# A change to a kernel

A Trainium2 kernel in raw Bass. Each change is traced through the code before it is run; then its result is given, and at the end why.

## The inputs

The reference program's inputs, by name, type and shape:

~~~text
x: float32 [3327, 128]
adj: float32 [3327, 3327]
L0_gnn_W: float32 [128, 128]
L0_gnn_b: float32 [128]
L1_gnn_Wq: float32 [1024, 128]
L1_gnn_Wk: float32 [1024, 128]
L1_gnn_Wv: float32 [1024, 128]
L1_gnn_Wo: float32 [128, 1024]
L2_gnn_W: float32 [128, 128]
L2_gnn_b: float32 [128]
L3_gnn_weight: float32 [128, 128]
L3_gnn_att_src: float32 [1, 128]
L3_gnn_att_dst: float32 [1, 128]
~~~

## The kernel

This version passes the check below. Parts that the changes do not touch are left out, as marked.

~~~python
from contextlib import ExitStack
import concourse.bass as bass
# ... lines 3 to 8 stand in the diff
P = 128
N = 3327
F = 128
BLOCKS = -(-N // P)
NP = BLOCKS * P
FULL = (BLOCKS - 1) * P
LAST = N - FULL
HALF = BLOCKS // 2
HEADS = 8
BATCHES = 128
QCOLS = HEADS * F
VG = HEADS + 1
SCALE = float(F) ** -0.5
EPS = 1e-5
BANK = 512
SPLITS = 2
# ... lines 25 to 28 left out
GROUPS = NP * P
VROWS = NP + 2
LOAD = 16
PART_BUFS = 3
NAT_BUFS = 4
TURN_BUFS = 3
EDGE_LOADS = 3
TILE_BUFS = 3
ACC_BUFS = 3
O_BUFS = 6
DEN_COLS = 6 * P
LEAK = 0.2
CHUNKS = ((24, 2), (0, 8), (8, 8), (16, 8))
ACROSS = 8
WIDTH = ACROSS * P
SHARE = WIDTH // 4
DVE_SLOTS = 2
ADJ_SLOTS = BLOCKS + 2
FEW_AT, KEYS_AT = 21, (13, 17)
# ... lines 48 to 53 stand in the diff
RING = 4
class Chain:
    def __init__(self, eng, sem):
        self.eng, self.sem, self.n = eng, sem, 0
# ... lines 58 to 61 left out
class Memory:
# ... lines 63 to 69 left out
    def sb(self, name, shape, dt=F32):
        return self.stack.enter_context(self.nc.sbuf_tensor(name, list(shape), dt))
    def sem(self, name):
        self.used.append(self.nc.alloc_semaphore(name))
        return self.used[-1]
    def sems(self, name, n):
        return [self.sem(f"{name}{k}") for k in range(n)]
def bcast(ap, n):
    p, a = ap.shape
    return ap.unsqueeze(2).to_broadcast([p, a, n])
def inverse_root(nc, link, root, tmp, value):
    v = nc.vector
    link(v.reciprocal(root, root))
    link(v.tensor_tensor(tmp, root, root, ALU.mult))
    link(v.tensor_tensor(tmp, tmp, value, ALU.mult))
    link(v.tensor_scalar(tmp, tmp, -0.5, 1.5, ALU.mult, ALU.add))
    link(v.tensor_tensor(root, root, tmp, ALU.mult))
class RowNorm:
# ... lines 88 to 90 left out
        self.var, self.rstd, self.tmp = (mem.sb(f"{name}_{x}", [P, BLOCKS]) for x in ("var", "rstd", "tmp"))
# ... lines 92 to 97 left out
    def moments_of(self, nc, link, x, t):
# ... lines 99 to 106 left out
        v.tensor_scalar(self.columns(self.var, t), var, EPS, None, ALU.add).then_inc(self.var_ready, 1)
    def root(self, nc, act, t):
        act.wait_ge(self.var_ready, t + 1)
        nc.scalar.activation(self.columns(self.rstd, t), self.columns(self.var, t), ACT.Sqrt).then_inc(self.root_ready, 1)
    def scale(self, nc, dve, link, x, t):
        dve.wait_ge(self.root_ready, t + 1)
        inverse_root(nc, link, self.columns(self.rstd, t), self.columns(self.tmp, t), self.columns(self.var, t))
        for i in self.blocks(t):
            ins = nc.vector.tensor_scalar(x[:, i, :], x[:, i, :], self.moments[:, i, 0:1], self.rstd[:, i:i + 1],
                                          ALU.subtract, ALU.mult)
        ins.then_inc(self.normed, 1)
class Layer:
    def __init__(self, mem, name):
        self.w = mem.sb(name + "w", [P, F])
# ... lines 121 to 159 stand in the diff
        def _(sp):
            def load(i):
                b = i % NAT_BUFS
                if i < BLOCKS - 1:
                    sp.dma_start(nat[b][:, 0:N], regular[i]).then_inc(loaded[b], LOAD)
                else:
# ... lines 166 to 246 stand in the diff
            pool.wait_ge(ident_made, 1)
            nc.gpsimd.affine_select(out=keep.ident[:, :], in_=keep.ident[:, :], compare_op=ALU.not_equal,
                                    fill=1.0, base=0, pattern=[[-1, P]],
                                    channel_multiplier=1).then_inc(ident_made, 1)
        @block.vector
# ... lines 252 to 302 stand in the diff
        x_bank = ps[:, BANK * ACC_BUFS:BANK * ACC_BUFS + 2 * P]
        w_sets = 3 * HEADS * P // BANK
        w_banks = 8 - ACC_BUFS - 1
        first_set = 2
        block = stack.enter_context(nc.Block())
        def w_bank(n):
            at = BANK * (ACC_BUFS + 1 + n % w_banks)
# ... lines 310 to 330 stand in the diff
                pe.wait_ge(norm.normed, t + 1)
                if t:
                    pe.wait_ge(x_copied, 2 * t)
                for b in range(2):
                    ins = nc.tensor.transpose(x_bank[:, P * b:P * (b + 1)], x[:, 2 * t + b, :], keep.ident[:, :])
# ... lines 336 to 350 stand in the diff
                    if n >= w_banks:
                        pe.wait_ge(w_copied, n - w_banks + 1)
                    for k in range(BANK // P):
                        of, h = divmod(n * BANK // P + k, HEADS)
                        ins = nc.tensor.transpose(w_bank(n)[:, P * k:P * (k + 1)], w[:, of, h, :], keep.ident[:, :])
                    ins.then_inc(w_turned, 1)
                if i % 2 and t >= 1:
                    turn_x(t - 1)
# ... lines 359 to 379 stand in the diff
                    nc.scalar.activation(proj.w_t[:, BANK * n:BANK * (n + 1)], w_bank(n), ACT.Copy).then_inc(w_copied, 1)
                if i % 2:
                    if t >= 1:
                        copy_x(t - 1)
                    norm.root(nc, act, t)
            copy_x(pairs - 1)
        @block.vector
# ... lines 387 to 407 stand in the diff
    x_t, w_t = proj.x_t, proj.w_t.rearrange("p (n h c) -> p n h c", n=3, h=HEADS)
    with ExitStack() as stack:
        mem = Memory(nc, stack)
# ... lines 411 to 413 left out
        v_rows = [mem.sb(f"v_rows{b}", [P, BANK, VG]) for b in range(2)]
        ones_set, padded = mem.sem("v_ones_set"), mem.sem("qkv_padded")
        projected, rounded, squared = mem.sem("qk_projected"), mem.sem("qk_rounded"), mem.sem("qk_squared")
        rested, normed = mem.sem("qk_rested"), mem.sem("qk_normed")
        stored = mem.sems("qk_stored", PART_BUFS)
        v_projected, v_copied, v_stored = mem.sem("v_projected"), mem.sem("v_copied"), mem.sems("v_stored", 2)
        ps = keep.ps
# ... lines 421 to 428 left out
        def part(b, s, odd):
            return parts[b][:, s, :, odd, :].bitcast(F32R)
        def v_bank(h, rows):
            at = BANK * (6 + h % 2)
# ... lines 433 to 439 left out
        def _(sp):
            for u in range(units):
                i, b = u // 2, u % PART_BUFS
                at = slice(rows * P * i, rows * P * (i + 1))
# ... lines 444 to 450 left out
                if g is not None:
                    begin, end = v_groups[g]
                    upper = min(P, -(-(P - begin // BLOCKS) // 16) * 16)
                    lower = (P - end // BLOCKS) // 16 * 16
# ... lines 455 to 538 left out
def row_max_phase(nc, keep, adj, k_parts, q_parts, top, k_rows):
    k_of, q_of = by_batch(k_parts), by_batch(q_parts)
    with ExitStack() as stack:
        mem = Memory(nc, stack)
        nat = mem.sb("max_nat", [P, NP])
        k_tile = [k_rows[b][0:KROWS, :] for b in range(2)]
        q_tile = [mem.sb(f"max_q{b}", [KROWS, P]) for b in range(2)]
        junk = [mem.sb(f"max_junk{b}", [P, BANK]) for b in range(2)]
        segs = [mem.sb(f"max_segs{b}", [P, 8]) for b in range(2)]
        row_top = top.rearrange("p (i d) -> p i d", d=BATCHES)
        padded, loaded = mem.sem("max_padded"), mem.sems("max_loaded", 2)
# ... lines 550 to 552 left out
        ps = keep.ps
        pairs = BATCHES // 2
# ... lines 555 to 599 left out
        def _(dve):
# ... lines 601 to 628 left out
            v.tensor_copy(top[:, 0:N], ps[:, 0:N]).then_inc(top_copied, 1)
            v.memset(top[:, N:NP], 0.0)
def bound_phase(nc, keep, q_norms, k_norms, top, flag, ring, k_tile):
    with ExitStack() as stack:
        mem = Memory(nc, stack)
        q_len, k_len = mem.sb("b_q_len", [P, N]), mem.sb("b_k_len", [P, N])
        k_top, small = mem.sb("b_k_top", [P, 1]), mem.sb("b_small", [P, 2])
        most, all_most = mem.sb("b_most", [P, 2]), mem.sb("b_all_most", [P, 2])
        k_loaded, q_loaded = mem.sem("b_k_loaded"), mem.sem("b_q_loaded")
        squared, rooted = mem.sem("b_squared"), mem.sem("b_rooted")
        mosts, most_known, chain = mem.sem("b_mosts"), mem.sem("b_most_known"), mem.sem("b_chain")
        block = stack.enter_context(nc.Block())
        @block.sync
        def _(sp):
            sp.dma_start(k_len[:, :], k_norms[0:BATCHES * N].rearrange("(d n) -> d n", n=N)).then_inc(k_loaded, LOAD)
            sp.dma_start(q_len[:, :], q_norms[0:BATCHES * N].rearrange("(d n) -> d n", n=N)).then_inc(q_loaded, LOAD)
            for j in range(BLOCKS):
                ring.load(sp, 0, j, True)
        @block.vector
        def _(dve):
# ... lines 649 to 655 stand in the diff
            v.tensor_scalar(q_len[:, :], q_len[:, :], k_top[:, 0:1], None, ALU.mult).then_inc(squared, 1)
            dve.wait_ge(rooted, 1)
            v.reduce_max(most[:, 0:1], q_len[:, :], AX.X).then_inc(mosts, 1)
            link(v.tensor_scalar(top[:, 0:N], q_len[:, :], ROUND, HIGH / SCALE, ALU.mult, ALU.subtract))
# ... lines 660 to 666 stand in the diff
        def _(act):
            act.wait_ge(squared, 1)
            nc.scalar.activation(q_len[:, :], q_len[:, :], ACT.Sqrt).then_inc(rooted, 1)
        @block.gpsimd
        def _(pool):
# ... lines 672 to 674 left out
            pool.wait_ge(mosts, 2)
            nc.gpsimd.partition_all_reduce(all_most[:, :], most[:, :], P, bass.bass_isa.ReduceOp.max).then_inc(most_known, 1)
def shift_phase(nc, keep, top, q_shift):
    with ExitStack() as stack:
        mem = Memory(nc, stack)
        part = [mem.sb(f"s_part{s}", [P, NP]) for s in range(SPLITS)]
        rounded, rested, stored = mem.sem("s_rounded"), mem.sem("s_rested"), mem.sem("s_stored")
        block = stack.enter_context(nc.Block())
        @block.sync
        def _(sp):
            sp.wait_ge(rounded, 1)
            sp.dma_start(q_shift[0], part[0][:, :]).then_inc(stored, LOAD)
# ... lines 687 to 698 left out
class AdjRing:
    def __init__(self, mem, adj_t, factors):
        self.adj_t, self.factors = adj_t, factors
        self.tile = mem.sb("adj_ring", [P, ADJ_SLOTS * WIDTH])
        self.loaded = mem.sems("adj_ring_loaded", BLOCKS)
        self.keys = [self.tile[:, WIDTH * at:WIDTH * at + NP] for at in KEYS_AT]
    def block(self, c, j):
        width = CHUNKS[c][1] * P
        at = WIDTH * ((BLOCKS * (c - 1) + j) % ADJ_SLOTS) if c else WIDTH * FEW_AT + width * j
        return self.tile[:, at:at + width]
    def load(self, sp, c, j, factored):
        first, nb = CHUNKS[c]
        of = self.adj_t[first:first + nb, :, j, :]
        if factored and j in POOL_BLOCKS:
            of = self.factors[first:first + nb, :, POOL_BLOCKS.index(j), :]
        sp.dma_start(self.block(c, j).rearrange("p (i q) -> p i q", q=P), of.rearrange("i p q -> p i q")
                     ).then_inc(self.loaded[j], LOAD)
# ... lines 716 to 754 left out
        mem = Memory(nc, stack)
# ... lines 756 to 760 left out
        loaded = [mem.sems(f"{name}loaded{b}_", 2) for b in range(2)]
        v_loaded, cleared = mem.sems(name + "v_loaded", 2), mem.sem(name + "cleared")
        scores_ready = mem.sems(name + "scores_ready", 2)
        added, sums_exped, scores_exped, multiplied, batch_summed = (mem.sem(name + x) for x in (
            "added", "sums_exped", "scores_exped", "multiplied", "batch_summed"))
        warm = mem.sb(name + "warm", [P, 1])
        acc_read, stored = mem.sem(name + "acc_read"), mem.sems(name + "stored", 2)
        ps = keep.ps
# ... lines 769 to 772 left out
        acc = [ps[:, BANK * (6 + b):BANK * (6 + b) + SHARE] for b in range(2)]
# ... lines 774 to 794 left out
            def load(c, d, b):
                at, half = CHUNKS[c][0] * P, WIDTH // 2
                for (row, bank), sem in zip(halves_of_rows, loaded[b]):
                    if many(c) == 1:
                        first = at + (half if bank else 0)
                        given = [(d, k_tile[b], q_tile[b][:, :], slice(first, first + half))]
                    else:
                        given = [(4 * d + (2 if bank else 0) + n, keys[b][n], q_tile[b][:, SHARE * n:SHARE * (n + 1)],
                                  slice(at, at + SHARE)) for n in range(2)]
                    for batch, k_to, q_to, cols in given:
                        width = cols.stop - cols.start
                        load_k(sp, k_to, row, k_of[batch], sem)
                        load_q(sp, q_to, row, width, q_of[batch, :, cols], sem)
                        sp.dma_start(q_to[row + KROWS:row + SCORE_ROWS, 0:width], shift_of[batch, :, cols]
                                     ).then_inc(sem, LOAD)
# ... lines 810 to 827 left out
            def store(c, ready, d, b):
                sp.wait_ge(acc_read, ready)
                for g in range(4):
                    batch, at = (d, CHUNKS[c][0] * P + SHARE * g) if many(c) == 1 else (4 * d + g, CHUNKS[c][0] * P)
                    sp.dma_start(o_of[batch, :, at:at + SHARE], o_tile[b][32 * g:32 * g + VG, :]).then_inc(stored[b], LOAD)
# ... lines 833 to 939 left out
            def turn(pair, before, several, behind):
                unit = pair * 2
                for k in range(units):
                    for u in score_at[k]:
                        if u < units:
                            scores(u, several, unit, pair, before is not None)
                        elif behind is not None:
                            scores(u, behind, unit, pair, before is not None)
                    for u in weigh_at[k]:
                        if u >= 0:
                            weigh(u, several, unit, pair)
                        elif before is not None:
                            weigh(u, before, unit, pair)
# ... lines 953 to 1027 left out
        self.w, self.w_t = mem.sb("e_w", [P, F]), mem.sb("e_w_t", [P, F])
# ... lines 1029 to 1032 left out
        self.nat = [mem.sb(f"e_nat{b}", [P, NP]) for b in range(EDGE_LOADS)]
        self.w_loaded, self.loaded = mem.sem("e_w_loaded"), mem.sems("e_loaded", EDGE_LOADS)
    def load(self, sp, adj, i):
        b = i % EDGE_LOADS
        if i < BLOCKS - 1:
            sp.dma_start(self.nat[b][:, 0:N], adj[P * i:P * (i + 1)]).then_inc(self.loaded[b], LOAD)
        else:
            sp.dma_start(self.nat[b][0:112, 0:N], adj[FULL:FULL + 112]).then_inc(self.loaded[b], LOAD)
            sp.dma_start(self.nat[b][112:LAST, 0:N], adj[FULL + 112:N]).then_inc(self.loaded[b], LOAD)
# ... lines 1042 to 1044 left out
    pairs = BLOCKS // 2
    with ExitStack() as stack:
        mem = Memory(nc, stack)
        w = mem.sb("wo", [P, P, HEADS])
        w_t = mem.sb("wo_t", [P, HEADS, F])
# ... lines 1050 to 1052 left out
        x_t = [mem.sb(f"o_x_t{b}", [P, 2 * P]) for b in range(2)]
        norm = RowNorm(mem, "wo", 2)
        w_loaded, w_turned, w_copied = mem.sem("wo_loaded"), mem.sem("wo_turned"), mem.sem("wo_copied")
        loaded = mem.sems("o_loaded", O_BUFS)
        inverted, scaled, turned, copied, projected, added = (mem.sem("o_" + n) for n in (
            "inverted", "scaled", "turned", "copied", "projected", "added"))
        x_turned, x_copied, xw_done, z_ready = (mem.sem("o_" + n) for n in ("x_turned", "x_copied", "xw_done", "z_ready"))
        chain = mem.sem("wo_chain")
        ps = keep.ps
# ... lines 1062 to 1085 left out
            def project(t):
                pe.wait_ge(x_copied, t + 1)
                if t:
                    pe.wait_ge(z_ready, t)
                else:
                    pe.wait_ge(second.w_loaded, LOAD)
                for b in range(2):
                    ins = nc.tensor.matmul(xw_bank[:, F * b:F * (b + 1)], x_t[t % 2][:, P * b:P * (b + 1)],
                                           second.w[:, :], start=True, stop=True)
                ins.then_inc(xw_done, 1)
# ... lines 1096 to 1154 left out
            def scale_z(t):
                dve.wait_ge(xw_done, t + 1)
                v.tensor_tensor(second.z[:, 2 * t:2 * t + 2, :], xw_bank.rearrange("p (i f) -> p i f", f=F),
                                bcast(keep.deg2[:, 2 * t:2 * t + 2], F), ALU.mult).then_inc(z_ready, 1)
# ... lines 1159 to 1178 left out
    x, deg, bias = keep.x, keep.deg2, keep.bias2
    pairs = BLOCKS // 2
    with ExitStack() as stack:
        mem = Memory(nc, stack)
        tmp = [mem.sb(f"g2tmp{b}", [P, F]) for b in range(2)]
        x_t = [mem.sb(f"g2x_t{b}", [P, 2 * P]) for b in range(2)]
        by_src = [mem.sb(f"g2by_src{b}", [P, 2, F]) for b in range(2)]
        norm = RowNorm(mem, "g2", 2)
        acc_ready, added, scaled, done = (mem.sem("g2" + n) for n in ("acc_ready", "added", "scaled", "done"))
        att_set, w_turned, w_copied, by_dst_done, by_dst_copied = (mem.sem("g2" + n) for n in (
            "att_set", "w_turned", "w_copied", "by_dst_done", "by_dst_copied"))
        x_turned, x_copied, h_done, h_copied, by_src_set, src_summed = (mem.sem("g2" + n) for n in (
            "x_turned", "x_copied", "h_done", "h_copied", "by_src_set", "src_summed"))
        chain = mem.sem("g2chain")
        ps = keep.ps
        acc = [ps[:, BANK * b:BANK * b + F] for b in range(ACC_BUFS)]
        x_bank, h_bank, dst_bank = (ps[:, BANK * b:BANK * b + 2 * P] for b in (ACC_BUFS, ACC_BUFS + 1, ACC_BUFS + 2))
        w_bank = ps[:, BANK * 7:BANK * 7 + P]
# ... lines 1197 to 1214 left out
            def project(t):
                pe.wait_ge(x_copied, t + 1)
                if t:
                    pe.wait_ge(h_copied, 2 * t)
                for b in range(2):
                    nc.tensor.matmul(h_bank[:, F * b:F * (b + 1)], x_t[t % 2][:, P * b:P * (b + 1)], edge.w_t[:, :],
                                     start=True, stop=True)
                nc.tensor.matmul(dst_bank, edge.by_dst[:, :], x_t[t % 2][:, :], start=True, stop=True).then_inc(h_done, 1)
# ... lines 1223 to 1304 left out
def edge_phase(nc, keep, adj, out, edge):
    x, h, dst, src, nat = keep.x, edge.h, edge.dst, edge.src, edge.nat
    with ExitStack() as stack:
        mem = Memory(nc, stack)
# ... lines 1309 to 1312 left out
        both = [mem.sb(f"e_both{b}", [P, NP]) for b in range(2)]
# ... lines 1314 to 1319 left out
        padded, chain, src_ready = mem.sem("e_padded"), mem.sem("e_chain"), mem.sem("e_src_ready")
        cut, exped, tau_ready, both_ready, rest_added = (mem.sem("e_" + s) for s in (
            "cut", "exped", "tau_ready", "both_ready", "rest_added"))
        summed, weighed = mem.sem("e_summed"), mem.sem("e_weighed")
        z_copied, z_turned, den_copied, den_turned, den_read, joined = (mem.sem("e_" + s) for s in (
            "z_copied", "z_turned", "den_copied", "den_turned", "den_read", "joined"))
        out_stored = mem.sem("e_out_stored")
        ps = keep.ps
        half = 4 * BANK
# ... lines 1329 to 1398 left out
        def _(dve):
            v = nc.vector
            link = Chain(dve, chain)
# ... lines 1402 to 1424 left out
            v.tensor_copy(z_t[:, half:NP], ps[:, half:NP]).then_inc(z_copied, 1)
            dve.wait_ge(den_turned, 1)
            turned = ps[:, NP:8 * BANK].rearrange("p (k c) -> p c k", c=P)[:, 0:P:32, :]
            v.reciprocal(den[:, 0:4 * DEN_COLS // P].rearrange("p (g k) -> p g k", g=4), turned).then_inc(den_read, 1)
            v.reciprocal(den[:, 4 * DEN_COLS // P:BLOCKS], ps[:, NP + 1:NP + 1 + rest // P]).then_inc(den_read, 1)
            dve.wait_ge(den_read, 2)
            for t in range(2):
                dve.wait_ge(z_turned, min(-(-(norm.blocks(t)[-1] + 1) // 4) * 4, BLOCKS))
                for i in norm.blocks(t):
                    v.scalar_tensor_tensor(out=x[:, i, :], in0=ps[:, P * i:P * (i + 1)], scalar=den[:, i:i + 1],
                                           in1=x[:, i, :], op0=ALU.mult, op1=ALU.add).then_inc(joined, 1)
                dve.wait_ge(joined, norm.blocks(t)[-1] + 1)
# ... lines 1437 to 1439 left out
            norm.scale(nc, dve, link, x, 1)
class Kept:
    def __init__(self, mem):
        self.ps = mem.stack.enter_context(mem.nc.psum_tensor("ps", [P, 8 * BANK], F32))
        self.x = mem.sb("x", [P, BLOCKS, F])
        self.ident = mem.sb("ident", [P, P])
# ... lines 1446 to 1452 stand in the diff
        return nc.dram_tensor(name, shape, dt).ap()
    adj_t = scratch("adj_t", (BLOCKS, P, BLOCKS, P))
    q_parts, k_parts = scratch("q_parts", (PARTS, GROUPS)), scratch("k_parts", (PARTS, GROUPS))
    q_norms, k_norms = scratch("q_norms", (GROUPS,)), scratch("k_norms", (GROUPS,))
    q_shift = scratch("q_shift", (SPLITS, BATCHES, NP))
    factors = scratch("factors", (BLOCKS, P, len(POOL_BLOCKS), P))
    v_ext, o_rows = scratch("v_ext", (2 * P, VROWS, VG)), scratch("o_rows", (VG, GROUPS))
    with ExitStack() as stack:
        keep = Kept(Memory(nc, stack))
        with ExitStack() as begin:
# ... lines 1463 to 1470 stand in the diff
            ring = AdjRing(mem, adj_t, factors)
            k_tile = [mem.sb(f"a_k{b}", [P, NP]) for b in range(2)]
            with ExitStack() as bound_stack:
                mem = Memory(nc, bound_stack)
                top = mem.sb("top", [P, NP])
                flag = mem.sb("flag", [P, 1], mybir.dt.int32)
# ... lines 1477 to 1508 left out
~~~

## The check

Each version is built for the chip and then run in the instruction-level simulator with its race detector on. The run must end, and the outputs must be finite and agree with the reference within bounds. A version can fail by a data race, a semaphore race, a deadlock, NaN or inf, wrong values, a read of memory that it has not written, or a refusal by the build. The simulator fills memory that was never written with NaN and refuses most reads of bytes that still belong to an earlier tile.

## Change 1, to the kernel above

~~~diff
--- before.py
+++ after.py
@@ -3,6 +3,7 @@
 from concourse import mybir
 F32 = mybir.dt.float32
 F32R = mybir.dt.float32r
+I32 = mybir.dt.int32
 ALU = mybir.AluOpType
 ACT = mybir.ActivationFunctionType
 AX = mybir.AxisListType
@@ -48,6 +49,9 @@
 VALUES_FROM, KEYS_FROM = 13, 24
 FINISH_AT = 9
 HIGH, BOUND, ADJ_BOUND = 30.0, 40.0, 5.0
+ROOT_GUESS, ROOT_STEPS = 1597463007.0, 3
+LOW_BLOCKS = 12
+X_AT = 2
 ROUND = 1.0001
 POOL_BLOCKS = (0, 3, 6, 9, 13, 16, 19, 22)
 SETS = ((1, 2), (4, 5), (7, 8), (10, 11, 12), (14, 15), (17, 18), (20, 21), (23, 24, 25))
@@ -121,39 +125,50 @@
         self.z = mem.sb(name + "z", [P, BLOCKS, F])
         self.tile = [mem.sb(f"{name}tile{b}", [P, BLOCKS, P]) for b in range(TILE_BUFS)]
         self.w_loaded, self.loaded = mem.sem(name + "w_loaded"), mem.sems(name + "loaded", TILE_BUFS)
-    def load(self, sp, adj_t, i):
+    def load(self, sp, adj_t, i, begin=0):
         b = i % TILE_BUFS
-        sp.dma_start(self.tile[b][:, :, :].rearrange("p j q -> p (j q)"), adj_t[i].rearrange("p j q -> p (j q)")
-                     ).then_inc(self.loaded[b], LOAD)
+        sp.dma_start(self.tile[b][:, begin:BLOCKS, :].rearrange("p j q -> p (j q)"),
+                     adj_t[i][:, begin:BLOCKS, :].rearrange("p j q -> p (j q)")).then_inc(self.loaded[b], LOAD)
 class Projection:
     def __init__(self, mem):
         self.x_t = mem.sb("qkv_x_t", [P, NP])
         self.x_two = mem.sb("qkv_x_two", [P, BLOCKS // 2, 2, P])
         self.w_t = mem.sb("wqkv_t", [P, 3 * HEADS * P])
-def adjacency_phase(nc, keep, x_in, w0, b0, b2, att_src, att_dst, adj, adj_t, o_rows, layer, proj):
+def adjacency_phase(nc, keep, x_in, w0, b0, b2, att_src, att_dst, adj, adj_t, factors, o_rows, layer, proj):
     regular = adj[0:FULL].rearrange("(i p) m -> i p m", p=P)
     flat_t = adj_t.rearrange("i p j q -> i p (j q)")
     with ExitStack() as stack:
         mem = Memory(nc, stack)
         nat = [mem.sb(f"nat{b}", [P, NP]) for b in range(NAT_BUFS)]
-        tr = [mem.sb(f"tr{b}", [P, NP]) for b in range(TURN_BUFS)]
+        tr = [mem.sb(f"tr{b}", [P, BLOCKS, P]) for b in range(TURN_BUFS)]
+        factor = [mem.sb(f"g0factor{b}", [P, len(POOL_BLOCKS), P]) for b in range(TURN_BUFS)]
+        low = [mem.sb(f"g0low{b}", [P, F]) for b in range(2)]
         x_t, w_t = proj.x_t, proj.w_t[:, 0:F]
+        junk = proj.x_two[:, :, :, :].rearrange("p t k r -> p (t k r)")
         tail = mem.sb("o_tail", [VG, P])
-        positive, floor, tmp = (mem.sb("row_" + x, [P, BLOCKS]) for x in ("positive", "floor", "tmp"))
+        positive, floor, root, tmp = (mem.sb("row_" + x, [P, BLOCKS]) for x in ("positive", "floor", "root", "tmp"))
         zeroed, ident_made, x_loaded, kept_loaded = (mem.sem(x) for x in ("zeroed", "ident_made", "x_loaded", "kept_loaded"))
-        bias_loaded, x_turned, x_copied = mem.sem("bias_loaded"), mem.sem("g0x_turned"), mem.sem("g0x_copied")
-        projected, biased = mem.sem("g0projected"), mem.sem("g0biased")
-        degrees, roots = mem.sem("degrees"), mem.sem("roots")
+        bias_loaded, w_turned, w_copied = mem.sem("bias_loaded"), mem.sem("g0w_turned"), mem.sem("g0w_copied")
+        z_ready, acc_ready, added, joined = (mem.sem("g0" + n) for n in ("z_ready", "low_ready", "low_added", "low_joined"))
         loaded = mem.sems("adj_loaded", NAT_BUFS)
-        padded, last_zeroed, summed = mem.sem("adj_padded"), mem.sem("adj_last_zeroed"), mem.sem("adj_summed")
+        padded, last_zeroed = mem.sem("adj_padded"), mem.sem("adj_last_zeroed")
+        summed, squared = mem.sem("adj_summed"), mem.sem("adj_squared")
         turned, copied = mem.sems("half_turned", 2), mem.sems("half_copied", 2)
-        stored = mem.sems("adj_stored", TURN_BUFS)
+        made = mem.sem("g0made")
+        stored, kept = mem.sems("adj_stored", TURN_BUFS), mem.sems("g0kept", TURN_BUFS)
         chain = mem.sem("adj_chain")
         ps = keep.ps
-        w_bank = ps[:, 7 * BANK:7 * BANK + F]
+        halves = ((0, LOW_BLOCKS, 0), (LOW_BLOCKS, BLOCKS, 3 * BANK))
+        w_bank = ps[:, 7 * BANK + P:7 * BANK + P + F]
+        acc = ps[:, 7 * BANK:7 * BANK + F]
         last = (BLOCKS - 1) % NAT_BUFS
-        half = 4 * BANK
+        per = len(POOL_BLOCKS) // 2
         block = stack.enter_context(nc.Block())
+        def bank(h):
+            begin, end, at = halves[h]
+            return ps[:, at:at + P * (end - begin)]
+        def step(i):
+            return i if i < X_AT else i + 2
         def loads_of(i):
             return (i // NAT_BUFS + 1 + (i == BLOCKS - 1)) * LOAD
         @block.sync
@@ -166,81 +181,122 @@
                     sp.wait_ge(last_zeroed, 1)
                     sp.dma_start(nat[b][0:112, 0:N], adj[FULL:FULL + 112]).then_inc(loaded[b], LOAD)
                     sp.dma_start(nat[b][112:LAST, 0:N], adj[FULL + 112:N]).then_inc(loaded[b], LOAD)
-            def load_setup():
+            def load_x():
                 sp.wait_ge(zeroed, 2)
+                sp.dma_start(layer.w[:, :], w0).then_inc(layer.w_loaded, LOAD)
                 sp.dma_start(keep.x[:, 0:BLOCKS - 1, :], x_in[0:FULL].rearrange("(i p) f -> p i f", p=P)
                              ).then_inc(x_loaded, LOAD)
                 sp.dma_start(keep.x[0:LAST, BLOCKS - 1, :], x_in[FULL:N]).then_inc(x_loaded, LOAD)
-                sp.dma_start(layer.w[:, :], w0).then_inc(layer.w_loaded, LOAD)
                 sp.dma_start(keep.bias0[:, :], b0.partition_broadcast(P)).then_inc(bias_loaded, LOAD)
+            def load_kept():
                 sp.dma_start(keep.bias2[:, :], b2.partition_broadcast(P)).then_inc(kept_loaded, LOAD)
                 sp.dma_start(keep.att_src[:, :], att_src[0].partition_broadcast(P)).then_inc(kept_loaded, LOAD)
                 sp.dma_start(keep.att_dst[:, :], att_dst.rearrange("a f -> f a")).then_inc(kept_loaded, LOAD)
                 sp.dma_start(o_rows[:, N * P:NP * P], tail[:, :]).then_inc(kept_loaded, LOAD)
+            def keep_factors(i):
+                sp.wait_ge(made, 2 * i + 2)
+                sp.dma_start(factors[i], factor[i % TURN_BUFS][:, :, :]).then_inc(kept[i % TURN_BUFS], LOAD)
             for i in range(NAT_BUFS):
+                if i == X_AT:
+                    load_x()
                 load(i)
             for i in range(BLOCKS):
                 if i == BLOCKS - NAT_BUFS:
-                    load_setup()
+                    load_kept()
                 if i + NAT_BUFS < BLOCKS:
-                    sp.wait_ge(turned[1], i + 1)
+                    sp.wait_ge(turned[1], step(i) + 1)
                     sp.wait_ge(summed, i + 1)
+                    sp.wait_ge(squared, i + 1)
                     load(i + NAT_BUFS)
                 for h in range(2):
-                    sp.wait_ge(copied[h], i + 1)
-                sp.dma_start(flat_t[i], tr[i % TURN_BUFS][:, :]).then_inc(stored[i % TURN_BUFS], LOAD)
+                    sp.wait_ge(copied[h], step(i) + 1)
+                sp.dma_start(flat_t[i], tr[i % TURN_BUFS][:, :, :].rearrange("p j q -> p (j q)")
+                             ).then_inc(stored[i % TURN_BUFS], LOAD)
+                if i:
+                    keep_factors(i - 1)
+            keep_factors(BLOCKS - 1)
             sp.wait_ge(kept_loaded, 4 * LOAD)
-            sp.wait_ge(stored[0], LOAD)
-            layer.load(sp, adj_t, 0)
-            sp.wait_ge(stored[1], LOAD)
-            layer.load(sp, adj_t, 1)
-            sp.wait_ge(stored[2], LOAD)
-            layer.load(sp, adj_t, 2)
+            for i in range(TILE_BUFS):
+                sp.wait_ge(stored[i], LOAD)
+                layer.load(sp, adj_t, i, i + 1)
             for b in range(TURN_BUFS):
                 sp.wait_ge(stored[b], LOAD * len(range(b, BLOCKS, TURN_BUFS)))
+                sp.wait_ge(kept[b], LOAD * len(range(b, BLOCKS, TURN_BUFS)))
         @block.tensor
         def _(pe):
+            def turn(s, h, of):
+                begin, end, at = halves[h]
+                if s:
+                    pe.wait_ge(copied[h], s)
+                for j in range(begin, end):
+                    ins = nc.tensor.transpose(ps[:, at + P * (j - begin):at + P * (j - begin + 1)], of(j), keep.ident[:, :])
+                ins.then_inc(turned[h], 1)
+            def project(s, h):
+                begin, end, at = halves[h]
+                pe.wait_ge(copied[h], s)
+                for j in range(begin, end):
+                    ins = nc.tensor.matmul(ps[:, at + P * (j - begin):at + P * (j - begin + 1)], x_t[:, P * j:P * (j + 1)],
+                                           w_t, start=True, stop=True)
+                ins.then_inc(turned[h], 1)
+            def lower(i):
+                for h in range(2):
+                    pe.wait_ge(copied[h], step(i) + 1)
+                pe.wait_ge(z_ready, i + 1)
+                if i:
+                    pe.wait_ge(added, i)
+                for j in range(i + 1):
+                    ins = nc.tensor.matmul(acc, tr[i % TURN_BUFS][:, j, :], layer.z[:, j, :],
+                                           start=j == 0, stop=j == i)
+                ins.then_inc(acc_ready, 1)
             pe.wait_ge(ident_made, 2)
             pe.wait_ge(padded, NAT_BUFS)
             for i in range(BLOCKS):
                 b = i % NAT_BUFS
+                if i == X_AT:
+                    pe.wait_ge(layer.w_loaded, LOAD)
+                    nc.tensor.transpose(w_bank, layer.w[:, :], keep.ident[:, :]).then_inc(w_turned, 1)
+                    pe.wait_ge(x_loaded, 2 * LOAD)
+                    for h in range(2):
+                        turn(X_AT, h, lambda j: keep.x[:, j, :])
+                    pe.wait_ge(w_copied, 1)
+                    for h in range(2):
+                        project(X_AT + 1, h)
                 pe.wait_ge(loaded[b], loads_of(i))
                 for h in range(2):
-                    if i:
-                        pe.wait_ge(copied[h], i)
-                    for j in range(HALF * h, HALF * (h + 1)):
-                        col = half * h + P * (j - HALF * h)
-                        ins = nc.tensor.transpose(ps[:, col:col + P], nat[b][:, P * j:P * (j + 1)], keep.ident[:, :])
-                    ins.then_inc(turned[h], 1)
-            pe.wait_ge(x_loaded, 2 * LOAD)
-            pe.wait_ge(layer.w_loaded, LOAD)
-            pe.wait_ge(copied[0], BLOCKS)
-            pe.wait_ge(copied[1], BLOCKS)
-            for i in range(BLOCKS):
-                if i == HALF:
-                    nc.tensor.transpose(w_bank, layer.w[:, :], keep.ident[:, :]).then_inc(x_turned, 1)
-                ins = nc.tensor.transpose(ps[:, P * i:P * (i + 1)], keep.x[:, i, :], keep.ident[:, :])
-            ins.then_inc(x_turned, 1)
-            pe.wait_ge(x_copied, 3)
-            for i in range(BLOCKS):
-                ins = nc.tensor.matmul(ps[:, P * i:P * (i + 1)], x_t[:, P * i:P * (i + 1)], w_t, start=True, stop=True)
-            ins.then_inc(projected, 1)
+                    turn(step(i), h, lambda j: nat[b][:, P * j:P * (j + 1)])
+                if i == X_AT:
+                    for n in range(X_AT - 1):
+                        lower(n)
+                if i >= X_AT:
+                    lower(i - 1)
+            lower(BLOCKS - 1)
         @block.scalar
         def _(act):
             for i in range(BLOCKS):
                 b = i % TURN_BUFS
+                if i == X_AT:
+                    for h, (begin, end, at) in enumerate(halves):
+                        act.wait_ge(turned[h], X_AT + 1)
+                        nc.scalar.activation(x_t[:, P * begin:P * end], bank(h), ACT.Copy).then_inc(copied[h], 1)
+                act.wait_ge(loaded[i % NAT_BUFS], loads_of(i))
+                if i:
+                    act.wait_ge(squared, i)
+                nc.scalar.activation(junk[:, 0:N], nat[i % NAT_BUFS][:, 0:N], ACT.Square,
+                                     accum_out=keep.squares[:, i:i + 1]).then_inc(squared, 1)
                 if i >= TURN_BUFS:
                     act.wait_ge(stored[b], i // TURN_BUFS * LOAD)
+                    act.wait_ge(acc_ready, i - TURN_BUFS + 1)
+                for h, (begin, end, at) in enumerate(halves):
+                    act.wait_ge(turned[h], step(i) + 1)
+                    nc.scalar.activation(tr[b][:, begin:end, :].rearrange("p j q -> p (j q)"), bank(h), ACT.Copy
+                                         ).then_inc(copied[h], 1)
+                if i >= TURN_BUFS:
+                    act.wait_ge(kept[b], i // TURN_BUFS * LOAD)
                 for h in range(2):
-                    act.wait_ge(turned[h], i + 1)
-                    nc.scalar.activation(tr[b][:, HALF * P * h:HALF * P * (h + 1)], ps[:, half * h:half * h + HALF * P],
-                                         ACT.Copy).then_inc(copied[h], 1)
-            act.wait_ge(x_turned, 2)
-            nc.scalar.activation(x_t[:, 0:half], ps[:, 0:half], ACT.Copy).then_inc(x_copied, 1)
-            act.wait_ge(degrees, 1)
-            nc.scalar.activation(keep.deg2[:, :], keep.rowsum[:, :], ACT.Sqrt).then_inc(roots, 1)
-            act.wait_ge(degrees, 2)
-            nc.scalar.activation(keep.deg0[:, :], floor[:, :], ACT.Sqrt).then_inc(roots, 1)
+                    of = POOL_BLOCKS[per * h]
+                    act.wait_ge(copied[h], step(i) + 1)
+                    nc.scalar.activation(factor[b][:, per * h:per * (h + 1), :], tr[b][:, of:of + 3 * per - 2:3, :],
+                                         ACT.Exp, scale=2.0).then_inc(made, 1)
         @block.gpsimd
         def _(pool):
             nc.gpsimd.memset(keep.ident[:, :], 0.0).then_inc(ident_made, 1)
@@ -252,51 +308,81 @@
         def _(dve):
             v = nc.vector
             link = Chain(dve, chain)
+            def column(tile, i):
+                return tile[:, i:i + 1]
+            def sum_row(i):
+                b = i % NAT_BUFS
+                dve.wait_ge(loaded[b], loads_of(i))
+                v.reduce_sum(column(keep.rowsum, i), nat[b][:, 0:N], AX.X).then_inc(summed, 1)
+                dve.wait_ge(summed, i + 1)
+                link(v.tensor_scalar(column(keep.rowsum, i), column(keep.rowsum, i), 1.0, None, ALU.add))
+            def degree(i):
+                value, y, t = column(floor, i), column(root, i), column(tmp, i)
+                v.tensor_scalar(column(positive, i), column(keep.rowsum, i), 0.0, None, ALU.is_gt)
+                link(v.tensor_scalar(value, column(keep.rowsum, i), 1e-30, None, ALU.max))
+                link(v.tensor_scalar(y.bitcast(I32), value.bitcast(I32), -0.5, ROOT_GUESS, ALU.mult, ALU.add))
+                for n in range(ROOT_STEPS):
+                    link(v.scalar_tensor_tensor(out=t, in0=y, scalar=y, in1=value, op0=ALU.mult, op1=ALU.mult))
+                    link(v.tensor_scalar(t, t, -0.5, 1.5, ALU.mult, ALU.add))
+                    if n + 1 < ROOT_STEPS:
+                        link(v.tensor_tensor(y, y, t, ALU.mult))
+                    else:
+                        link(v.scalar_tensor_tensor(out=column(keep.deg0, i), in0=y, scalar=t, in1=column(positive, i),
+                                                    op0=ALU.mult, op1=ALU.mult))
+            def scale_z(i):
+                v.tensor_scalar(layer.z[:, i, :], layer.z[:, i, :], column(keep.deg0, i), None, ALU.mult
+                                ).then_inc(z_ready, 1)
+            def join(i):
+                dve.wait_ge(acc_ready, i + 1)
+                dve.wait_ge(z_ready, i + 1)
+                if i >= 2:
+                    dve.wait_ge(joined, i - 1)
+                v.tensor_tensor(low[i % 2][:, :], acc, layer.z[:, i, :], ALU.add).then_inc(added, 1)
+                dve.wait_ge(added, i + 1)
+                v.scalar_tensor_tensor(out=keep.x[:, i, :], in0=low[i % 2][:, :], scalar=column(keep.deg0, i),
+                                       in1=keep.x[:, i, :], op0=ALU.mult, op1=ALU.add).then_inc(joined, 1)
             v.memset(keep.x[96:P, BLOCKS - 1, :], 0.0).then_inc(zeroed, 1)
             v.memset(tail[:, :], 1.0).then_inc(zeroed, 1)
             v.memset(keep.ones[:, :], 1.0)
             for b in range(NAT_BUFS):
                 v.memset(nat[b][:, N:NP], 0.0).then_inc(padded, 1)
-            dve.wait_ge(padded, NAT_BUFS)
             for i in range(BLOCKS):
-                b = i % NAT_BUFS
-                dve.wait_ge(loaded[b], loads_of(i))
-                v.reduce_sum(keep.rowsum[:, i:i + 1], nat[b][:, 0:N], AX.X)
-                v.tensor_reduce(keep.absmax[:, i:i + 1], nat[b][:, 0:N], axis=AX.X, op=ALU.max,
-                                apply_absolute_value=True).then_inc(summed, 1)
+                if i > X_AT:
+                    join(i - X_AT - 1)
+                sum_row(i)
+                degree(i)
+                if i == X_AT - 1:
+                    dve.wait_ge(w_turned, 1)
+                    v.tensor_copy(w_t, w_bank).then_inc(w_copied, 1)
+                    dve.wait_ge(bias_loaded, LOAD)
+                    for h, (begin, end, at) in enumerate(halves):
+                        dve.wait_ge(turned[h], X_AT + 2)
+                        v.tensor_tensor(layer.z[:, begin:end, :], bank(h).rearrange("p (i f) -> p i f", f=F),
+                                        keep.bias0[:, :].unsqueeze(1).to_broadcast([P, end - begin, F]), ALU.add
+                                        ).then_inc(copied[h], 1)
+                    for h in range(2):
+                        dve.wait_ge(copied[h], X_AT + 2)
+                    for n in range(X_AT - 1):
+                        scale_z(n)
+                if i >= X_AT - 1:
+                    scale_z(i)
                 if i == BLOCKS - NAT_BUFS:
-                    dve.wait_ge(turned[1], BLOCKS - NAT_BUFS)
-                    dve.wait_ge(summed, BLOCKS - NAT_BUFS)
+                    dve.wait_ge(turned[1], step(BLOCKS - 1 - NAT_BUFS) + 1)
+                    dve.wait_ge(squared, BLOCKS - NAT_BUFS)
                     v.memset(nat[last][96:P, :], 0.0).then_inc(last_zeroed, 1)
-            dve.wait_ge(summed, BLOCKS)
-            v.tensor_scalar(keep.rowsum[:, :], keep.rowsum[:, :], 1.0, None, ALU.add).then_inc(degrees, 1)
-            dve.wait_ge(degrees, 1)
-            link(v.tensor_scalar(positive[:, :], keep.rowsum[:, :], 0.0, None, ALU.is_gt))
-            v.tensor_scalar(floor[:, :], keep.rowsum[:, :], 1e-30, None, ALU.max).then_inc(degrees, 1)
-            dve.wait_ge(x_turned, 2)
-            v.tensor_copy(w_t, w_bank).then_inc(x_copied, 1)
-            v.tensor_copy(x_t[:, half:NP], ps[:, half:NP]).then_inc(x_copied, 1)
-            dve.wait_ge(projected, 1)
-            dve.wait_ge(bias_loaded, LOAD)
-            v.tensor_tensor(layer.z[:, :, :], ps[:, 0:NP].rearrange("p (i f) -> p i f", f=F),
-                            keep.bias0[:, :].unsqueeze(1).to_broadcast([P, BLOCKS, F]), ALU.add).then_inc(biased, 1)
-            dve.wait_ge(roots, 2)
-            inverse_root(nc, link, keep.deg2[:, :], tmp[:, :], keep.rowsum[:, :])
-            inverse_root(nc, link, keep.deg0[:, :], tmp[:, :], floor[:, :])
-            link(v.tensor_tensor(keep.deg0[:, :], keep.deg0[:, :], positive[:, :], ALU.mult))
-def first_phase(nc, keep, adj_t, factors, weights, layer, proj):
+            for i in range(BLOCKS - X_AT - 1, BLOCKS):
+                join(i)
+def first_phase(nc, keep, adj_t, weights, layer, proj):
     x, z, deg = keep.x, layer.z, keep.deg0
-    pairs, mid = BLOCKS // 2, BLOCKS // 2
+    pairs, upper = BLOCKS // 2, BLOCKS - 1
     with ExitStack() as stack:
         mem = Memory(nc, stack)
         w = mem.sb("wqkv", [P, 3, HEADS, F])
-        tmp = [mem.sb(f"g0tmp{b}", [P, F]) for b in range(2)]
-        factor = [mem.sb(f"g0factor{b}", [P, len(POOL_BLOCKS), P]) for b in range(TILE_BUFS)]
         norm = RowNorm(mem, "g0", 2)
+        root_tmp = mem.sb("g0root_tmp", [P, BLOCKS])
         w_loaded, w_turned, w_copied = mem.sem("wqkv_loaded"), mem.sem("wqkv_turned"), mem.sem("wqkv_copied")
-        z_ready, acc_ready, added, done = (mem.sem("g0" + n) for n in ("z_ready", "acc_ready", "added", "done"))
+        acc_ready, done, rooted = (mem.sem("g0" + n) for n in ("acc_ready", "done", "rooted"))
         x_turned, x_copied = mem.sem("g0xn_turned"), mem.sem("g0xn_copied")
-        made, kept = mem.sem("g0made"), mem.sems("g0kept", TILE_BUFS)
         chain = mem.sem("g0chain")
         ps = keep.ps
         acc = [ps[:, BANK * b:BANK * b + F] for b in range(ACC_BUFS)]
@@ -310,21 +396,11 @@
             return ps[:, at:at + BANK]
         @block.sync
         def _(sp):
-            def store(k):
-                sp.wait_ge(made, 2 * k + 2)
-                sp.dma_start(factors[k], factor[k % TILE_BUFS][:, :, :]).then_inc(kept[k % TILE_BUFS], LOAD)
             for n, weight in enumerate(weights):
                 sp.dma_start(w[:, n], weight.rearrange("(c h) f -> c h f", h=HEADS)).then_inc(w_loaded, LOAD)
-            store(0)
-            for i in range(TILE_BUFS, BLOCKS):
-                sp.wait_ge(made, 2 * (i - TILE_BUFS) + 2)
+            for i in range(TILE_BUFS, upper):
                 sp.wait_ge(acc_ready, i - TILE_BUFS + 1)
-                layer.load(sp, adj_t, i)
-                store(i - 2)
-            store(BLOCKS - 2)
-            store(BLOCKS - 1)
-            for b in range(TILE_BUFS):
-                sp.wait_ge(kept[b], len(range(b, BLOCKS, TILE_BUFS)) * LOAD)
+                layer.load(sp, adj_t, i, i + 1)
         @block.tensor
         def _(pe):
             def turn_x(t):
@@ -336,15 +412,14 @@
                 ins.then_inc(x_turned, 1)
             for i in range(BLOCKS):
                 b, t = i % TILE_BUFS, i // 2
-                pe.wait_ge(layer.loaded[b], (i // TILE_BUFS + 1) * LOAD)
-                if i >= ACC_BUFS:
-                    pe.wait_ge(added, i - ACC_BUFS + 1)
-                for j in range(BLOCKS):
-                    if i == 0 and j in (0, mid):
-                        pe.wait_ge(z_ready, 1 + j // mid)
-                    ins = nc.tensor.matmul(acc[i % ACC_BUFS], layer.tile[b][:, j, :], z[:, j, :],
-                                           start=j == 0, stop=j == BLOCKS - 1)
-                ins.then_inc(acc_ready, 1)
+                if i < upper:
+                    pe.wait_ge(layer.loaded[b], (i // TILE_BUFS + 1) * LOAD)
+                    if i >= ACC_BUFS:
+                        pe.wait_ge(done, i - ACC_BUFS + 1)
+                    for j in range(i + 1, BLOCKS):
+                        ins = nc.tensor.matmul(acc[i % ACC_BUFS], layer.tile[b][:, j, :], z[:, j, :],
+                                               start=j == i + 1, stop=j == BLOCKS - 1)
+                    ins.then_inc(acc_ready, 1)
                 n = i - first_set
                 if 0 <= n < w_sets:
                     pe.wait_ge(w_loaded, 3 * LOAD)
@@ -359,21 +434,14 @@
             turn_x(pairs - 1)
         @block.scalar
         def _(act):
-            per = len(POOL_BLOCKS) // 2
             def copy_x(t):
                 act.wait_ge(x_turned, t + 1)
                 nc.scalar.activation(proj.x_t[:, 2 * P * t:2 * P * (t + 1)], x_bank, ACT.Copy).then_inc(x_copied, 1)
                 nc.scalar.activation(proj.x_two[:, t, :, :], x_bank.rearrange("p (r k) -> p k r", k=2), ACT.Copy
                                      ).then_inc(x_copied, 1)
+            nc.scalar.activation(keep.deg2[:, :], keep.rowsum[:, :], ACT.Sqrt).then_inc(rooted, 1)
             for i in range(BLOCKS):
-                b, t = i % TILE_BUFS, i // 2
-                act.wait_ge(layer.loaded[b], (i // TILE_BUFS + 1) * LOAD)
-                if i >= TILE_BUFS:
-                    act.wait_ge(kept[b], i // TILE_BUFS * LOAD)
-                for n in range(2):
-                    of = POOL_BLOCKS[per * n]
-                    nc.scalar.activation(factor[b][:, per * n:per * (n + 1), :],
-                                         layer.tile[b][:, of:of + 3 * per - 2:3, :], ACT.Exp, scale=2.0).then_inc(made, 1)
+                t = i // 2
                 n = i - first_set
                 if 0 <= n < w_sets:
                     act.wait_ge(w_turned, n + 1)
@@ -387,21 +455,16 @@
         def _(dve):
             v = nc.vector
             link = Chain(dve, chain)
-            for n in range(2):
-                part = z[:, mid * n:mid * (n + 1), :]
-                v.tensor_tensor(part, part, bcast(deg[:, mid * n:mid * (n + 1)], F), ALU.mult).then_inc(z_ready, 1)
-            dve.wait_ge(z_ready, 2)
+            dve.wait_ge(rooted, 1)
+            inverse_root(nc, link, keep.deg2[:, :], root_tmp[:, :], keep.rowsum[:, :])
             for i in range(BLOCKS):
                 b, t = i % 2, i // 2
-                dve.wait_ge(acc_ready, i + 1)
-                if i >= 2:
-                    dve.wait_ge(done, i - 1)
-                v.tensor_tensor(tmp[b][:, :], acc[i % ACC_BUFS], z[:, i, :], ALU.add).then_inc(added, 1)
-                dve.wait_ge(added, i + 1)
-                v.scalar_tensor_tensor(out=x[:, i, :], in0=tmp[b][:, :], scalar=deg[:, i:i + 1], in1=x[:, i, :],
-                                       op0=ALU.mult, op1=ALU.add).then_inc(done, 1)
+                if i < upper:
+                    dve.wait_ge(acc_ready, i + 1)
+                    v.scalar_tensor_tensor(out=x[:, i, :], in0=acc[i % ACC_BUFS], scalar=deg[:, i:i + 1], in1=x[:, i, :],
+                                           op0=ALU.mult, op1=ALU.add).then_inc(done, 1)
                 if b:
-                    dve.wait_ge(done, i + 1)
+                    dve.wait_ge(done, min(i + 1, upper))
                     norm.moments_of(nc, link, x, t)
                     norm.scale(nc, dve, link, x, t)
 def projection_phase(nc, keep, proj, parts_of, norms_of, v_ext):
@@ -649,7 +712,7 @@
             v = nc.vector
             link = Chain(dve, chain)
             v.memset(top[:, N:NP], 0.0)
-            v.reduce_max(most[:, 1:2], keep.absmax[:, :], AX.X).then_inc(mosts, 1)
+            v.reduce_max(most[:, 1:2], keep.squares[:, :], AX.X).then_inc(mosts, 1)
             dve.wait_ge(k_loaded, LOAD)
             link(v.reduce_max(k_top[:, :], k_len[:, :], AX.X))
             dve.wait_ge(q_loaded, LOAD)
@@ -660,7 +723,7 @@
             link(v.tensor_scalar(top[:, 0:N], top[:, 0:N], 0.0, None, ALU.max))
             dve.wait_ge(most_known, 1)
             link(v.tensor_scalar(small[:, 0:1], all_most[:, 0:1], BOUND / (SCALE * ROUND), None, ALU.is_le))
-            link(v.tensor_scalar(small[:, 1:2], all_most[:, 1:2], ADJ_BOUND, None, ALU.is_le))
+            link(v.tensor_scalar(small[:, 1:2], all_most[:, 1:2], ADJ_BOUND * ADJ_BOUND, None, ALU.is_le))
             link(v.tensor_tensor(small[:, 0:1], small[:, 0:1], small[:, 1:2], ALU.mult))
             link(v.tensor_copy(flag[:, :], small[:, 0:1]))
         @block.scalar
@@ -1446,7 +1509,7 @@
         self.ones = mem.sb("ones", [P, 1])
         self.bias0, self.bias2 = mem.sb("bias0", [P, F]), mem.sb("bias2", [P, F])
         self.att_src, self.att_dst = mem.sb("att_src", [P, F]), mem.sb("att_dst", [P, 1])
-        self.rowsum, self.absmax = mem.sb("rowsum", [P, BLOCKS]), mem.sb("absmax", [P, BLOCKS])
+        self.rowsum, self.squares = mem.sb("rowsum", [P, BLOCKS]), mem.sb("squares", [P, BLOCKS])
         self.deg0, self.deg2 = mem.sb("deg0", [P, BLOCKS]), mem.sb("deg2", [P, BLOCKS])
 def program(nc, x, adj, w0, b0, wq, wk, wv, wo, w2, b2, w3, att_src, att_dst, out):
     def scratch(name, shape, dt=F32):
@@ -1463,8 +1526,8 @@
             proj = Projection(Memory(nc, begin))
             with ExitStack() as layer:
                 first = Layer(Memory(nc, layer), "g0")
-                adjacency_phase(nc, keep, x, w0, b0, b2, att_src, att_dst, adj, adj_t, o_rows, first, proj)
-                first_phase(nc, keep, adj_t, factors, (wq, wk, wv), first, proj)
+                adjacency_phase(nc, keep, x, w0, b0, b2, att_src, att_dst, adj, adj_t, factors, o_rows, first, proj)
+                first_phase(nc, keep, adj_t, (wq, wk, wv), first, proj)
             projection_phase(nc, keep, proj, (q_parts, k_parts), (q_norms, k_norms), v_ext)
         with ExitStack() as heads:
             mem = Memory(nc, heads)
~~~

### Trace

1. The hunks in order.
   - Constants: `I32`, `ROOT_GUESS`, `ROOT_STEPS`, `LOW_BLOCKS = 12` and `X_AT = 2`.
   - `Layer.load` gains `begin`.
   - Adjacency setup: `tr` becomes 3-D. `factor` (three), `low` (two) and `root` are new, and `junk` aliases `proj.x_two`. PSUM is split as `halves`, with `acc` and `w_bank` in bank 7.
   - Sync: x is loaded early, factor stores move here, and `squared` is waited for.
   - Tensor: `turn`, `project` and `lower`.
   - Scalar: Square with `accum_out`, and Exp into `factor`.
   - Vector: per-block degree, `scale_z` and `join`.
   - `first_phase`: upper blocks only, with no z scaling, `tmp` or `factor`.
   - `bound_phase`: `squares` against `ADJ_BOUND * ADJ_BOUND`.
   - `Kept` and `program`: `absmax` becomes `squares`, and arguments move.

2. Sizes. BLOCKS = 26, NP = 3328, FULL = 3200 and LAST = 127. Half 0 is 12 blocks, 1536 columns, banks 0-2. Half 1 is 14 blocks, columns 1536-3327, banks 3-6. `acc` is columns 0-127 of bank 7 and `w_bank` is columns 128-255. No 128-column output crosses a bank, and the halves share none.

3. Do the counts on `turned[h]` and `copied[h]` stay in step? Blocks 0 and 1 give 1 and 2, the x transpose gives 3, the projection gives 4, and block 2 (`step` = 4) gives 5. The increments of `copied[h]` come from ScalarE, except the fourth, from VectorE. VectorE waits `turned[h], X_AT + 2`, which follows PE's wait for copied 3. PE's next `turn` waits for copied 4 before ScalarE can make 5. The two incrementing engines are therefore ordered, and each bank is read before PE rewrites it.

4. Bank 7: PE waits `w_copied, 1` before `project`, so VectorE has read `w_bank` before `lower(0)`. `lower(i)` waits `added, i`, and `join` waits `acc_ready, i + 1`. No two engines meet there. One accumulation group is open at a time, starting at j == 0.

5. Can the start deadlock? VectorE at i = 1 waits for `w_turned`, which PE gives at i = 2 after blocks 0 and 1; those need `ident_made`, `padded`, their loads and ScalarE copies. ScalarE at i = 2 copies x after turned 3. VectorE then adds the bias and scales z 0 and 1. PE does block 2, then `lower(0)`, then `lower(1)`, which waits for added 1 from `join(0)` at VectorE's i = 3. VectorE reaches it after loads 2 and 3 alone are needed. The start closes.

6. A middle trip, i = 10: ScalarE waits for stored block 7, `acc_ready` 8 (`lower(7)`, in PE trip 8) and kept block 7 (issued in Sync trip 8). All lie behind. `lower(9)` in PE trip 10 needs added 9, `join(8)` in VectorE trip 11, which needs only load 11 afterwards. It closes.

7. The last load: Sync trip 21 waits for turned 24, summed 22 and squared 22, then `last_zeroed`. VectorE trip 22 needs `join(19)`, PE trip 20, and turned 24, PE trip 21. Those need ScalarE trips 20 and 21, whose kept waits reach block 18 at most, issued in Sync trip 19. No cycle exists. `nat[1]` receives six loads and then two: 8 * 16 = 128 = `loads_of(25)`.

8. Reuse of `tr`: at trip i, `stored[b]` covers the DMA and `acc_ready, i - TURN_BUFS + 1` covers the matmuls of block i-3. The Exp read of block i-3 precedes the Square of trip i-1 on ScalarE, which the Trainium skill's PSUM page gives as a strict FIFO, so `act.wait_ge(squared, i)` covers that read too. `junk` is serialised by `act.wait_ge(squared, i)`. `factor[b]` waits for `kept[b]`. Exp selects 0,3,6,9 and 13,16,19,22, each within its half.

9. Is the new degree arithmetic legal? `y.bitcast(I32)` has equal element size. VectorE converts int32 to fp32, so the guess rounds to multiples of 64 here, a relative error near 1e-5 in a guess three Newton steps refine. The floor of 1e-30 gives y near 1e15, whose square stays finite. Every dependent step goes through `link`; the writes to `positive` precede later linked ones on the same engine.

10. Values: `lower` sums j = 0..i and `join` adds the self term; `first_phase` adds deg times j = i+1..25. Block 25 has no upper part, and `done` tops out at 25, matching `min(i + 1, upper)`. `layer.load(..., i + 1)` fills exactly what is read. A row's sum of squares is at least its largest square, so the new flag is only stricter.

11. Space: `proj`, `Layer` and `Kept` are live during `adjacency_phase`, and `factor` moved from a phase without `nat` and `tr` into the one that has them. Bytes per partition:
    - Kept, printed members: 13312 + 512 + 4 + 1024 + 512 + 4 + 416 = 15784.
    - Projection: 13312 + 13312 + 12288 = 38912.
    - Layer: 512 + 13312 + 39936 = 53760.
    - Adjacency: nat 53248, tr 39936, factor 3 * 4096 = 12288, low 1024, tail 512, four row tiles 416: 107424.

    The total is 215880.

12. Does 215880 fit? The Trainium skill's SBUF page gives 224 KiB active less 16 KiB of DMA-descriptor scratch, about 208 KiB, 212992 bytes. The sum is 2888 bytes over. Could anything be shared? `junk` already aliases `x_two`. `proj` is made in `begin`, `first` in `layer`, and neither stack closes before the call. The old phase lacked factor, low and root: 215880 - 12288 - 1024 - 104 = 202464, which fitted. Padding only adds. Whether this build shrinks the scratch is not printed; at the full 224 KiB, 229376, the phase would fit.

13. Weighing: the semaphore chains, banks and arithmetic close. The one fault is capacity: allocating `adjacency_phase` beside `proj` and `first` exceeds the usable partition by 2888 bytes, met while building, before any instruction runs. The doubt is only the scratch size. The forecast is a refusal for space.

Verdict before the run: the build refuses it (chance of passing: 42 in 100).

### Result

The version passed the check.

## Why change 1 passed

A near version failed with a data race:

~~~text
PsumBankConflict: PSUM bank conflict (core 0): DVE READ(ps) and the earlier PE WRITE(ps) both use PSUM bank 7, partitions 0-31, and nothing orders them: the earlier instruction is PE instruction #134 and engine DVE is only synchronized with PE instructions through #132.
Prior Instruction I-455 :  PE Matmult out=[dt.float32@ps_set+3712:[[4096, 128], [1, 128]]] in=[dt.float32@g0z_set+128:[[3328, 128], [1, 128]], dt.float32@tr1_set+128:[[3328, 128], [1, 128]]] start_tensor_calc=False stop_tensor_calc=True tile_size=(128, 128) tile_position=(0, 0)  update:S[g0low_ready]++1
[cut]
~~~

From that version to this one:

~~~diff
--- before.py
+++ after.py
@@ -160,6 +160,6 @@
         ps = keep.ps
         halves = ((0, LOW_BLOCKS, 0), (LOW_BLOCKS, BLOCKS, 3 * BANK))
-        w_bank = ps[:, 7 * BANK + 3 * P:7 * BANK + 3 * P + F]
-        acc = [ps[:, 7 * BANK + P * b:7 * BANK + P * b + F] for b in range(ACC_BUFS)]
+        w_bank = ps[:, 7 * BANK + P:7 * BANK + P + F]
+        acc = ps[:, 7 * BANK:7 * BANK + F]
         last = (BLOCKS - 1) % NAT_BUFS
         per = len(POOL_BLOCKS) // 2
@@ -243,8 +243,8 @@
                     pe.wait_ge(copied[h], step(i) + 1)
                 pe.wait_ge(z_ready, i + 1)
-                if i >= ACC_BUFS:
-                    pe.wait_ge(added, i - ACC_BUFS + 1)
+                if i:
+                    pe.wait_ge(added, i)
                 for j in range(i + 1):
-                    ins = nc.tensor.matmul(acc[i % ACC_BUFS], tr[i % TURN_BUFS][:, j, :], layer.z[:, j, :],
+                    ins = nc.tensor.matmul(acc, tr[i % TURN_BUFS][:, j, :], layer.z[:, j, :],
                                            start=j == 0, stop=j == i)
                 ins.then_inc(acc_ready, 1)
@@ -338,5 +338,5 @@
                 if i >= 2:
                     dve.wait_ge(joined, i - 1)
-                v.tensor_tensor(low[i % 2][:, :], acc[i % ACC_BUFS], layer.z[:, i, :], ALU.add).then_inc(added, 1)
+                v.tensor_tensor(low[i % 2][:, :], acc, layer.z[:, i, :], ALU.add).then_inc(added, 1)
                 dve.wait_ge(added, i + 1)
                 v.scalar_tensor_tensor(out=keep.x[:, i, :], in0=low[i % 2][:, :], scalar=column(keep.deg0, i),
@@ -348,4 +348,6 @@
                 v.memset(nat[b][:, N:NP], 0.0).then_inc(padded, 1)
             for i in range(BLOCKS):
+                if i > X_AT:
+                    join(i - X_AT - 1)
                 sum_row(i)
                 degree(i)
@@ -369,7 +371,5 @@
                     dve.wait_ge(squared, BLOCKS - NAT_BUFS)
                     v.memset(nat[last][96:P, :], 0.0).then_inc(last_zeroed, 1)
-                if i >= X_AT:
-                    join(i - X_AT)
-            for i in range(BLOCKS - X_AT, BLOCKS):
+            for i in range(BLOCKS - X_AT - 1, BLOCKS):
                 join(i)
 def first_phase(nc, keep, adj_t, weights, layer, proj):
~~~

The place most easily broken is bank 7, where PE accumulates the lower-triangle sums and VectorE reads them back. In the near version three accumulators, `acc[i % ACC_BUFS]`, sat at 128-column offsets inside that one bank, and PE waited only `added, i - ACC_BUFS + 1`. PE could therefore write one slot while VectorE read another. The message shows this: a VectorE read of bank 7 against a PE matmult at `ps_set+3712`, which is 7 * 512 + 128, the second slot. VectorE was synchronized with PE only through #132, and the write is #134.

The rule is stated on the PSUM skill page: two engines conflict by bank and quadrant, not by address, so disjoint columns do not help.

The passing version has one `acc` and
`if i:` / `pe.wait_ge(added, i)`.
`added` is incremented by the `tensor_tensor` that reads `acc`, so `lower(i)` begins only after the read for block i-1. `join` in turn waits `acc_ready, i + 1`. The two alternate strictly. The other user of the bank, `w_bank`, is read before `w_copied, 1`, which PE waits for before any `lower`.

The `join` calls also move from the end of one VectorE trip to the head of the next, `join(i - X_AT - 1)` before `sum_row(i)`. VectorE's order of work is the same in both versions, so the repair lies in PE's wait and the single `acc`.

On a chip. No chip run of this version is shown, and a pass in the simulator leaves that open.

The trace in hindsight. Steps 12 and 13 went wrong. Step 11 totals 215880 bytes and step 12 compares that with 212992, assuming the 16 KiB scratch of the SBUF page is held back in this build. Step 12 admits that the scratch size is not printed and that 229376 would hold the phase, yet step 13 calls the shortage "The one fault". The build took the kernel, so the limit used was not the one that applied. The printed code could not fix that limit, and the verdict should have rested on the ordering.

The allocation sum itself recounts correctly for the printed members, as does 202464 for the old phase.

Step 4 reached the place that mattered and quoted `added, i`. Its closing is right but short: it does not say that the bank, rather than the columns, decides. Step 5 words one thing loosely: `join(0)` at VectorE's i = 3 precedes `sum_row(3)`, so load 3 is not needed for it.

To carry over. When accumulators are moved into one PSUM bank, check that the matmul's wait covers the last read of any slot in that bank, since separate columns do not separate engines.
